# A change to a kernel

A Trainium2 kernel in raw Bass. Each change is traced through the code before it is run; then its result is given, and at the end why.

## The inputs

The reference program's inputs, by name, type and shape:

~~~text
x: float32 [8, 512, 512]
ctx_1024: float32 [8, 512, 512]
L0_attn_Wq: float32 [512, 512]
L0_attn_bq: float32 [512]
L0_attn_Wk: float32 [512, 512]
L0_attn_bk: float32 [512]
L0_attn_Wv: float32 [512, 512]
L0_attn_bv: float32 [512]
L0_attn_dist_emb: float32 [1023, 32]
L0_attn_Wo: float32 [512, 512]
L0_attn_bo: float32 [512]
L0_attn_ln_gamma: float32 [512]
L0_attn_ln_beta: float32 [512]
L0_xattn_Wq: float32 [16, 512, 64]
L0_xattn_bq: float32 [16, 64]
L0_xattn_Wk: float32 [16, 512, 64]
L0_xattn_bk: float32 [16, 64]
L0_xattn_Wv: float32 [16, 512, 64]
L0_xattn_bv: float32 [16, 64]
L0_xattn_Wo: float32 [1024, 512]
L0_xattn_bo: float32 [512]
L0_ffn_slot_query: float32 [1, 16, 512]
L0_ffn_d_Wq: float32 [512, 512]
L0_ffn_d_Wk: float32 [512, 512]
L0_ffn_d_Wv: float32 [512, 512]
L0_ffn_d_Wo: float32 [512, 512]
L0_ffn_d_bq: float32 [512]
L0_ffn_d_bk: float32 [512]
L0_ffn_d_bv: float32 [512]
L0_ffn_d_bo: float32 [512]
L0_ffn_c_Wq: float32 [512, 512]
L0_ffn_c_Wk: float32 [512, 512]
L0_ffn_c_Wv: float32 [512, 512]
L0_ffn_c_Wo: float32 [512, 512]
L0_ffn_c_bq: float32 [512]
L0_ffn_c_bk: float32 [512]
L0_ffn_c_bv: float32 [512]
L0_ffn_c_bo: float32 [512]
L0_ffn_e_ln_g: float32 [16, 512]
L0_ffn_e_ln_b: float32 [16, 512]
L0_ffn_e_W1: float32 [16, 512, 2048]
L0_ffn_e_b1: float32 [16, 2048]
L0_ffn_e_Wg: float32 [16, 512, 2048]
L0_ffn_e_bg: float32 [16, 2048]
L0_ffn_e_W2: float32 [16, 2048, 512]
L0_ffn_e_b2: float32 [16, 512]
~~~

## The kernel

This version passes the check below. Parts that the changes do not touch are left out, as marked.

~~~python
import concourse.bass as bass
from concourse import mybir
from contextlib import ExitStack
F32 = mybir.dt.float32
F32R = mybir.dt.float32r
ALU = mybir.AluOpType
ACT = mybir.ActivationFunctionType
AX = mybir.AxisListType
B, S, E = 8, 512, 512
P = 128
T4 = S // P
K4 = E // P
H = 16
D = E // H
HQ = P // D
QUADS = B * (H // HQ)
NT = HQ * T4
# ... lines 18 to 28 stand in the diff
def self_attention(nc, dr, sem):
    with ExitStack() as ctx:
        def sb(name, shape, dt=F32):
            return ctx.enter_context(nc.sbuf_tensor(name, shape, dt))
        def ps(name, shape):
            return ctx.enter_context(nc.psum_tensor(name, shape, F32))
        xT = sb("a_xT", [P, K4, S])
        wq, wk, wv = (sb(f"a_w{n}", [P, K4, E]) for n in "qkv")
        cols = sb("a_cols", [P, H // HQ, 3])
        hi = {n: sb(f"a_hi_{n}", [P, S], F32R) for n in "qk"}
        lo = {n: sb(f"a_lo_{n}", [P, S], F32R) for n in "qk"}
        qs = [sb(f"a_qs{i}", [P, HQ, S], F32R) for i in range(2)]
        ks = [sb(f"a_ks{i}", [P, HQ, S], F32R) for i in range(2)]
        eq = sb("a_eq", [P, 1024], F32R)
        ek = sb("a_ek", [P, 1024], F32R)
        emask = sb("a_emask", [P, 2])
        stage_q = [sb(f"a_stage_q{i}", [P, T4, WIN]) for i in range(2)]
        stage_k = [sb(f"a_stage_k{i}", [P, T4, WIN]) for i in range(2)]
        rq = [sb(f"a_rq{i}", [P, 2, S]) for i in range(4)]
        rk = [sb(f"a_rk{i}", [P, T4, S]) for i in range(HQ)]
        sc = [sb(f"a_sc{i}", [P, S]) for i in range(SC)]
        mx, sm, inv = (sb(f"a_{n}", [P, SC]) for n in ("mx", "sm", "inv"))
        pt = sb("a_pt", [P, HQ, T4, S])
        v = [sb(f"a_v{i}", [P, S]) for i in range(4)]
        cx = sb("a_cx", [P, S])
        ident = sb("a_ident", [P, P])
        ps_q = ps("a_ps_q", [P, 2, 512])
        ps_k = ps("a_ps_k", [P, 2, 512])
        ps_s = [ps(f"a_ps_s{i}", [P, 512]) for i in range(2)]
        ps_t = ps("a_ps_t", [P, 512])
        ps_c = ps("a_ps_c", [P, 512])
        def counts(value):
            return not isinstance(value, int) or value > 0
        def inside(g):
            return not isinstance(g, int) or 0 <= g < QUADS
        def steps(e, quad):
            for g in (-2, -1, 0):
                quad(g, g % 4)
            with e.Fori(1, QUADS - 3, 4) as g:
                for j in range(4):
                    quad(g + j, (1 + j) % 4)
            for g in range(QUADS - 3, QUADS + 1):
                quad(g, g % 4)
        def ahead(g, j, i):
            n = i + LEAD
            return g + n // NT, (j + n // NT) % 4, n % NT
        block = ctx.enter_context(nc.Block())
        @block.sync
        def _(sp):
            def settle():
                sp.sem_inc(sem["a_sp_waited"], 1)
            def write(g, j, h):
                for kind, st in (("q", stage_q), ("k", stage_k)):
                    sp.wait_ge(sem[f"a_{kind}_staged"], NT * g + T4 * h + T4)
                    settle()
                    out = dr[f"a_band_{kind}"][j % 2, h]
                    sp.dma_start(out, st[h % 2][:, :, :]).then_inc(sem[f"a_{kind}_written{h % 2}"], 16)
            def sheared(kind, j, t0, nt):
                b = dr[f"a_band_{kind}"]
                base = (j % 2 * HQ + t0 // T4) * P * T4 * WIN + t0 % T4 * WIN + P - 1
                return bass.AP(tensor=b.tensor, offset=base, ap=[[T4 * WIN - 1, P], [WIN, nt], [1, S]])
            def read(g, j, h):
                sp.wait_ge(sem[f"a_k_written{h % 2}"], 16 * (2 * g + h // 2 + 1))
                settle()
                free = NT * g + T4 * (h - 3)
                if counts(free):
                    sp.wait_ge(sem["a_summed"], free)
                    settle()
                sp.dma_start(rk[h][:, :, :], sheared("k", j, T4 * h, T4)).then_inc(sem[f"a_rk{h}"], 16)
                for half in range(2):
                    if half == 0:
                        sp.wait_ge(sem[f"a_q_written{h % 2}"], 16 * (2 * g + h // 2 + 1))
                        settle()
                    free = NT * g + T4 * (h - 2) + 2 * half + 2
                    if not (isinstance(g, int) and g == 0 and h < 2):
                        sp.wait_ge(sem["a_summed"], free)
                        settle()
                    n = 2 * (h % 2) + half
                    sp.dma_start(rq[n][:, :, :], sheared("q", j, T4 * h + 2 * half, 2)).then_inc(sem[f"a_rq{n}"], 16)
            def store(g):
                sp.wait_ge(sem["a_cx_out"], g + 1)
                settle()
                sp.dma_start(dr["a_ctxT"](g), cx[:, :]).then_inc(sem["a_stored"], 16)
            def quad(g, j):
                for h in range(HQ):
                    if inside(g + 1):
                        write(g + 1, (j + 1) % 4, h)
                    if h == 0 and inside(g):
                        read(g, j, HQ - 1)
                    elif h and inside(g + 1):
                        read(g + 1, (j + 1) % 4, h - 1)
                    if h == 0 and inside(g - 1):
                        store(g - 1)
            for k in range(K4):
                sp.dma_start(xT[:, k, :], dr["xT"](0)[:, k, :]).then_inc(sem[f"a_x_in{k}"], 16)
                sp.dma_start(wq[:, k, :], dr["a_wq"][:, k, :]).then_inc(sem["a_wq_in"], 16)
            sp.dma_start(cols[:, :, :], dr["a_cols"]).then_inc(sem["a_cols_in"], 16)
            sp.dma_start(wk[:, :, :], dr["a_wk"]).then_inc(sem["a_wk_in"], 16)
            sp.dma_start(emask[:, :], dr["emask"]).then_inc(sem["a_tables_in"], 16)
            for i, n in enumerate(["dist_rev", "dist_fwd"]):
                sp.dma_start(pt[:, i, 0:2, :].rearrange("p a b -> p (a b)"), dr[n]).then_inc(sem["a_tables_in"], 16)
            sp.dma_start(wv[:, :, :], dr["a_wv"]).then_inc(sem["a_wv_in"], 16)
            sp.dma_start(ident[:, :], dr["ident"]).then_inc(sem["a_ident_in"], 16)
            steps(sp, quad)
            sp.wait_ge(sem["a_stored"], 16 * QUADS)
        @block.tensor
        def _(pe):
            def score(g, j, i):
                h, t = i // T4, i % T4
                if t == 0:
                    pe.wait_ge(sem[f"a_rk{h}"], 16 * g + 16)
                free = NT * g + i - 1
                if counts(free):
                    pe.wait_ge(sem["a_summed"], free)
                out = ps_s[i % 2]
                pe.matmul(out[:, :], qs[j % 2][:, h, t * P:(t + 1) * P], ks[j % 2][:, h, :], start=True, stop=False)
                for r in range(T4):
                    mm = pe.matmul(out[:, r * P:(r + 1) * P], rk[h][:, r, t * P:(t + 1) * P], ident[:, :],
                                   is_transpose=True, start=False, stop=(r == T4 - 1))
                mm.then_inc(sem["a_score"], 1)
            def turn(g, i):
                n = NT * g + i
                pe.wait_ge(sem["a_normed"], n + 1)
                if counts(n):
                    pe.wait_ge(sem["a_pt_out"], n)
                for r in range(T4):
                    mm = pe.transpose(ps_t[:, r * P:(r + 1) * P], sc[i % SC][:, r * P:(r + 1) * P], ident[:, :])
                mm.then_inc(sem["a_turned"], 1)
# ... lines 157 to 163 stand in the diff
                    if counts(free):
                        pe.wait_ge(sem[f"a_{kind}_staged"], free)
                    for n in range(2):
                        mm = pe.matmul(out[:, n, 0:WIN // 2], src[j % 2][:, h, t * P:(t + 1) * P],
                                       table[:, w + n * (WIN // 2):w + (n + 1) * (WIN // 2)], start=True, stop=True)
                    mm.then_inc(sem[f"a_{kind}_band"], 1)
            def project_qk(g, j, which, k):
                if which == 0:
                    if k == 0 and inside(g - 3):
                        pe.wait_ge(sem["a_cx_out"], g - 2)
                    elif k == 0 and counts(g):
                        pe.wait_ge(sem["a_v_out"], g)
                    if j == 0:
                        pe.wait_ge(sem[f"a_x_in{k}"], 16 * (g // 4) + 16)
                elif k == 0:
                    pe.wait_ge(sem["a_lo"], 2 * g + 1)
                mm = pe.matmul(ps_c[:, :], (wq, wk)[which][:, k, j * P:(j + 1) * P], xT[:, k, :],
                               start=(k == 0), stop=(k == K4 - 1))
                if k == K4 - 1:
                    mm.then_inc(sem["a_qk_ready"], 1)
            def project_v(g, j, t):
                if t == 0:
                    pe.wait_ge(sem["a_lo"], 2 * g + 2)
                for k in range(K4):
                    mm = pe.matmul(ps_c[:, t * P:(t + 1) * P], xT[:, k, t * P:(t + 1) * P], wv[:, k, j * P:(j + 1) * P],
                                   start=(k == 0), stop=(k == K4 - 1))
                if t == T4 - 1:
# ... lines 191 to 198 stand in the diff
                                       pt[:, h, r, :], start=(r == 0), stop=(r == T4 - 1))
                mm.then_inc(sem["a_cx_ready"], 1)
            def quad(g, j):
# ... lines 202 to 226 stand in the diff
            pe.wait_ge(sem["a_ident_in"], 16)
            pe.wait_ge(sem["a_tables"], 2)
            steps(pe, quad)
        @block.scalar
        def _(act):
            def softexp(g, i):
                n = i % SC
                act.wait_ge(sem["a_summed"], NT * g + i + 1)
                act.activation(sc[n][:, :], sc[n][:, :], ACT.Exp, bias=mx[:, n:n + 1], scale=-1.0,
                               accum_out=sm[:, n:n + 1]).then_inc(sem["a_exped"], 1)
            def stage(g, j, i):
                h, t = i // T4, i % T4
                for kind, src, st in (("q", ps_q, stage_q), ("k", ps_k, stage_k)):
                    act.wait_ge(sem[f"a_{kind}_band"], NT * g + i + 1)
                    free = 16 * (2 * g + h // 2)
                    if t == 0 and counts(free):
                        act.wait_ge(sem[f"a_{kind}_written{h % 2}"], free)
                    act.activation(st[h % 2][:, t, :].rearrange("p (a n) -> p a n", a=2),
# ... lines 245 to 252 stand in the diff
                act.wait_ge(sem["a_v_ready"], g)
                for k in range(K4):
# ... lines 255 to 269 stand in the diff
        def _(dve):
            def tables():
                dve.wait_ge(sem["a_tables_in"], 48)
                top = qs[1][:, 0:2, :].rearrange("p a b -> p (a b)")
                n = 0
                for i, dst in enumerate((eq, ek)):
                    x = pt[:, i, 0:2, :].rearrange("p a b -> p (a b)")
                    rest = pt[:, i, 2:4, :].rearrange("p a b -> p (a b)")
                    mask = emask[:, i:i + 1]
                    dve.tensor_copy(top, x).then_inc(sem["a_tab"], 1)
                    dve.wait_ge(sem["a_tab"], n + 1)
                    dve.tensor_tensor(rest, x, top.bitcast(F32), ALU.subtract).then_inc(sem["a_tab"], 1)
                    dve.wait_ge(sem["a_tab"], n + 2)
                    dve.tensor_scalar(x, top.bitcast(F32), mask, None, ALU.mult).then_inc(sem["a_tab"], 1)
                    dve.wait_ge(sem["a_tab"], n + 3)
                    dve.tensor_scalar(pt[:, 2 + i, 0:2, :].rearrange("p a b -> p (a b)"), rest, mask, None, ALU.mult)\
                       .then_inc(sem["a_tab"], 1)
                    dve.wait_ge(sem["a_tab"], n + 4)
                    dve.tensor_tensor(rest, rest, pt[:, 2 + i, 0:2, :].rearrange("p a b -> p (a b)"), ALU.subtract)\
                       .then_inc(sem["a_tab"], 1)
                    dve.wait_ge(sem["a_tab"], n + 5)
                    dve.tensor_tensor(dst[:, :], x, rest, ALU.add).then_inc(sem["a_tables"], 1)
                    n += 5
# ... lines 293 to 319 stand in the diff
            def add_max(g, i):
                h, half, n = i // T4, i // 2 % 2, i % SC
                rn = 2 * (h % 2) + half
                dve.wait_ge(sem["a_score"], NT * g + i + 1)
                dve.wait_ge(sem[f"a_rq{rn}"], 16 * (2 * g + h // 2 + 1))
                free = NT * g + i + 1 - SC
                if counts(free):
                    dve.wait_ge(sem["a_turned"], free)
                dve.sem_inc(sem["a_dve_waited"], 1)
                dve.tensor_tensor_reduce(out=sc[n][:, :], in0=ps_s[i % 2][:, :], in1=rq[rn][:, i % 2, :],
                                         scale=-SCALE_A, scalar=BIG, op0=ALU.add, op1=ALU.min,
                                         accum_out=mx[:, n:n + 1]).then_inc(sem["a_summed"], 1)
            def invert(g, i):
                n = i % SC
                dve.wait_ge(sem["a_exped"], NT * g + i + 1)
                dve.reciprocal(inv[:, n:n + 1], sm[:, n:n + 1]).then_inc(sem["a_inverse"], 1)
            def pt_out(g, i):
                h, t = i // T4, i % T4
                dve.wait_ge(sem["a_turned"], NT * g + i + 1)
                if i == 0 and counts(g):
                    dve.wait_ge(sem["a_cx_ready"], g)
                dve.tensor_copy(pt[:, h, :, t * P:(t + 1) * P],
                                ps_t[:, :].rearrange("p (r n) -> p r n", r=T4)).then_inc(sem["a_pt_out"], 1)
            def cx_out(g, j):
                dve.wait_ge(sem["a_cx_ready"], g + 1)
                if counts(g):
                    dve.wait_ge(sem["a_stored"], 16 * g)
                dve.sem_inc(sem["a_dve_waited"], 1)
# ... lines 348 to 353 stand in the diff
                        invert(g, i - 1)
                    elif i == 0 and inside(g - 1):
# ... lines 356 to 373 stand in the diff
        @block.gpsimd
        def _(pool):
            def norm(g, i):
                n = i % SC
                pool.wait_ge(sem["a_inverse"], NT * g + i + 1)
# ... lines 379 to 402 stand in the diff
                    if i and inside(g):
# ... lines 404 to 416 stand in the diff
          + [f"{kind}_written{i}" for kind in "qk" for i in range(2)]]
UNITS = B * T4
EPS_ATTN, EPS = 1e-12, 1e-5
def project_norm(nc, dr, sem, z, chunks, affine):
    with ExitStack() as ctx:
        def sb(name, shape, dt=F32):
            return ctx.enter_context(nc.sbuf_tensor(z + name, shape, dt))
        def ps(name, shape):
            return ctx.enter_context(nc.psum_tensor(z + name, shape, F32))
        R = 8
        SCALES0, SHIFT, SCALES1, TURN, OUT = (1, 2, 3, 4, 5) if affine else (None, 0, 1, 2, 3)
        wo = sb("wo", [P, chunks, E])
        cT = [sb(f"cT{i}", [P, chunks, P]) for i in range(R)]
        x = [sb(f"x{i}", [P, E]) for i in range(R)]
        xb = [sb(f"xb{i}", [P, E]) for i in range(R)]
        xg = [sb(f"xg{i}", [P, E]) for i in range(R)] if affine else None
        h = [sb(f"h{i}", [P, E]) for i in range(R)]
        y = [sb(f"y{i}", [P, E]) for i in range(R)]
        yT = [sb(f"yT{i}", [P, K4, P]) for i in range(R)]
        st = [sb(f"st{i}", [P, 2, 16]) for i in range(R)]
        bo = sb("bo", [P, E])
        gamma = sb("gamma", [P, E]) if affine else None
        beta = sb("beta", [P, E]) if affine else None
        eps = sb("eps", [P, 2])
        ident = sb("ident", [P, P])
        ps_o = [ps(f"ps_o{i}", [P, 512]) for i in range(4)]
        ps_y = [ps(f"ps_y{i}", [P, 512]) for i in range(2)]
        const_in = 16 * (5 if affine else 3)
        rounds = (0, 1) if affine else (1,)
        def steps(e, step):
            for s in range(R):
                step(s, s)
            with e.Fori(R, UNITS - R, R) as s:
                for j in range(R):
                    step(s + j, j)
            for s in range(UNITS - R, UNITS + R):
                step(s, s % R)
        def has(s, lag):
            return not isinstance(s, int) or 0 <= s - lag < UNITS
        def early(s, n):
            return isinstance(s, int) and s < n
        block = ctx.enter_context(nc.Block())
        @block.sync
        def _(sp):
            def settle():
                sp.sem_inc(sem[z + "sp_waited"], 1)
            def load(u, j):
                if not early(u, R):
                    sp.wait_ge(sem[z + "projected"], u - R + 1)
                    settle()
                    sp.wait_ge(sem[z + "biased"], u - R + 1)
                    settle()
                sp.dma_start(cT[j][:, :, :], dr[z + "cT"](u)).then_inc(sem[f"{z}in{j}"], 16)
                sp.dma_start(x[j][:, :], dr[z + "x"](u)).then_inc(sem[f"{z}in{j}"], 16)
            def store(u, j):
                sp.wait_ge(sem[z + "y"], u + 1)
                settle()
                sp.dma_start(dr[z + "y"](u), y[j][:, :]).then_inc(sem[f"{z}stored{j}"], 16)
                sp.wait_ge(sem[z + "yT"], u + 1)
                settle()
                sp.dma_start(dr[z + "yT"](u), yT[j][:, :, :]).then_inc(sem[f"{z}stored{j}"], 16)
# ... lines 478 to 482 left out
            for j in range(R):
                sp.sem_inc(sem[f"{z}stored{j}"], 32)
# ... lines 485 to 494 left out
        @block.tensor
        def _(pe):
# ... lines 497 to 503 left out
            def turn(u, j):
                pe.wait_ge(sem[z + "y"], u + 1)
                if not early(u, 2):
                    pe.wait_ge(sem[z + "yT"], u - 1)
                for k in range(K4):
                    mm = pe.transpose(ps_y[j % 2][:, k * P:(k + 1) * P], y[j][:, k * P:(k + 1) * P], ident[:, :])
                mm.then_inc(sem[z + "turned"], 1)
            def step(s, j):
                if has(s, 0):
                    project(s, j)
                if has(s, TURN):
                    turn(s - TURN, (j - TURN) % R)
            pe.wait_ge(sem[z + "const_in"], const_in)
            steps(pe, step)
        @block.gpsimd
        def _(pool):
            def step(s, j):
# ... lines 521 to 527 left out
                pool.sem_inc(sem[z + "pool_waited"], 1)
# ... lines 529 to 535 left out
        @block.vector
        def _(dve):
            def stats(u, j, r):
# ... lines 539 to 541 left out
                dve.sem_inc(sem[z + "dve_waited"], 1)
# ... lines 543 to 557 left out
            def shift(u, j):
                dve.wait_ge(sem[z + "normed"], u + 1)
# ... lines 560 to 585 left out
        @block.scalar
        def _(act):
# ... lines 588 to 591 left out
            def norm(u, j, r):
                act.wait_ge(sem[f"{z}scales{r}"], u + 1)
                dst, done = (h[j], "normed") if r == 0 else (y[j], "y")
                if r == 1:
                    act.wait_ge(sem[f"{z}stored{j}"], (u - j) * (32 // R) + 32)
                act.activation(dst[:, :], h[j][:, :], ACT.Identity, bias=st[j][:, r, 10:11],
# ... lines 598 to 609 left out
def norm_sems(z):
    return [z + n for n in ["sp_waited", "pool_waited", "dve_waited", "const_in", "projected", "biased", "biased_h", "y", "yT",
                            "summed", "turned", "shifted", "scaled", "normed", "eps", "bn0", "bn1",
# ... lines 613 to 622 left out
def cross_attention(nc, dr, sem):
    with ExitStack() as ctx:
        def sb(name, shape, dt=F32):
            return ctx.enter_context(nc.sbuf_tensor(name, shape, dt))
        def ps(name, shape):
            return ctx.enter_context(nc.psum_tensor(name, shape, F32))
# ... lines 629 to 651 left out
        block = ctx.enter_context(nc.Block())
        @block.sync
        def _(sp):
            def settle():
                sp.sem_inc(sem["b_sp_waited"], 1)
# ... lines 657 to 676 left out
            for i in range(2):
                sp.sem_inc(sem[f"b_stored{i}"], 16)
# ... lines 679 to 695 left out
        @block.tensor
        def _(pe):
            def unit(n, par, u):
                if u == 0:
                    pe.wait_ge(sem[f"b_in{par}"], (n - par) * 56 + 112)
                if u in (0, 2):
                    if not (isinstance(n, int) and n == 0):
                        pe.wait_ge(sem["b_qk_out"], 3 * n - (1 if u == 0 else 0))
                if u == 4 and not (isinstance(n, int) and n == 0):
                    pe.wait_ge(sem["b_v_out"], n)
                if u < 4:
                    i, name, src = (0, "q", xT) if u < 2 else (1, "k", cT)
                    for k in (2 * (u % 2), 2 * (u % 2) + 1):
                        mm = pe.matmul(ps_p[:, i, :], w[name][par][:, k, :], src[par][:, k, :],
# ... lines 710 to 719 left out
            def score(n, par, i):
# ... lines 721 to 723 left out
                if not (isinstance(n, int) and n == 0 and i < 2):
# ... lines 725 to 727 left out
            def turn(n, i):
                pe.wait_ge(sem["b_normed"], NP * n + i + 1)
                if not (isinstance(n, int) and n == 0 and i < 2):
                    pe.wait_ge(sem["b_pt_out"], NP * n + i - 1)
                for r in range(i % T4 + 1):
                    mm = pe.transpose(ps_t[i % 2][:, r * P:(r + 1) * P], sc[i][:, r * P:(r + 1) * P], ident[:, :])
                mm.then_inc(sem["b_turned"], 1)
            def context(n, par):
                pe.wait_ge(sem["b_pt_out"], NP * n + NP)
                for r in range(T4):
                    for h in range(2):
                        mm = pe.matmul(ps_c[KD * h:KD * (h + 1), r * P:S], v[par][:, r, KD * h:KD * (h + 1)],
                                       pt[par][:, h, r, r * P:S], start=(r == 0), stop=(r == T4 - 1))
                mm.then_inc(sem["b_cx_ready"], 1)
            def pe_pair(n, par, first=False, last=False):
                for i in range(NP):
                    score(n, par, i)
                    if i == LAG and not first:
                        context(n - 1, 1 - par)
                    if i < 6 and not last:
                        unit(n + 1, 1 - par, i)
                    if i >= LAG:
                        turn(n, i - LAG)
                    elif not first:
                        turn(n - 1, NP + i - LAG)
# ... lines 753 to 760 left out
            for i in range(NP - LAG, NP):
                turn(PAIRS - 1, i)
            context(PAIRS - 1, 1)
        @block.scalar
        def _(act):
            def q_out(n, par):
                act.wait_ge(sem["b_q_ready"], n + 1)
                for h in range(2):
                    r = slice(KD * h, KD * (h + 1))
# ... lines 770 to 795 left out
        @block.vector
        def _(dve):
            def v_out(n, par):
# ... lines 799 to 802 left out
            def add_max(n, i):
                c = S - width(i)
                dve.wait_ge(sem["b_score"], NP * n + i + 1)
                if not (isinstance(n, int) and n == 0):
                    dve.wait_ge(sem["b_turned"], NP * (n - 1) + i + 1)
                dve.sem_inc(sem["b_dve_waited"], 1)
# ... lines 809 to 814 left out
            def pt_out(n, par, i):
                h, t = i // T4, i % T4
                dve.wait_ge(sem["b_turned"], NP * n + i + 1)
                dve.tensor_copy(pt[par][:, h, 0:t + 1, t * P:(t + 1) * P],
                                ps_t[i % 2][:, 0:width(i)].rearrange("p (r n) -> p r n", n=P))\
                   .then_inc(sem["b_pt_out"], 1)
            def cx_out(n, par):
                dve.wait_ge(sem["b_cx_ready"], n + 1)
                dve.wait_ge(sem[f"b_stored{par}"], (n - par) * 8 + 16)
                dve.tensor_copy(cx[par][:, :], ps_c[:, :]).then_inc(sem["b_cx_out"], 1)
            def dve_pair(n, par, first=False, last=False):
                for i in range(NP):
# ... lines 827 to 829 left out
                    if i >= LAG:
                        pt_out(n, par, i - LAG)
                    elif not first:
                        pt_out(n - 1, 1 - par, NP + i - LAG)
                    if i == LAG + 1 and not first:
                        cx_out(n - 1, 1 - par)
                    if i == NP - 1 and not last:
                        v_out(n + 1, 1 - par)
# ... lines 838 to 841 left out
            v_out(0, 0)
# ... lines 843 to 847 left out
            for i in range(NP - LAG, NP):
                pt_out(PAIRS - 1, 1, i)
            cx_out(PAIRS - 1, 1)
        @block.gpsimd
        def _(pool):
            def norm(n, i):
                pool.wait_ge(sem["b_inverse"], NP * n + i + 1)
                pool.sem_inc(sem["b_pool_waited"], 1)
# ... lines 856 to 866 left out
SCALE_F = float(D) ** -0.5
# ... lines 868 to 875 left out
def inside(s, lag, n):
    return not isinstance(s, int) or 0 <= s - lag < n
def early(s, n):
    return isinstance(s, int) and s < n
def slot_attention(nc, dr, sem):
    with ExitStack() as ctx:
        def sb(name, shape, dt=F32):
            return ctx.enter_context(nc.sbuf_tensor("c_" + name, shape, dt))
        def ps(name, shape):
            return ctx.enter_context(nc.psum_tensor("c_" + name, shape, F32))
# ... lines 886 to 891 left out
        qd = sb("qd", [P, K4, HQ, NS])
# ... lines 893 to 910 left out
        block = ctx.enter_context(nc.Block())
        @block.sync
        def _(sp):
            def settle():
                sp.sem_inc(sem["c_sp_waited"], 1)
# ... lines 916 to 932 left out
        @block.tensor
        def _(pe):
# ... lines 935 to 943 left out
            def turn(b, j):
                pe.wait_ge(sem["c_probs"], 2 * b + 2)
                if not early(b, 1):
                    pe.wait_ge(sem["c_pt"], 2 * b)
                for t in range(2):
                    for r in range(T4):
                        mm = pe.transpose(ps_t[:, t, r * P:(r + 1) * P], sc[j][:, t, r * P:(r + 1) * P], ident[:, :])
                    mm.then_inc(sem["c_turned"], 1)
# ... lines 952 to 978 left out
            def step(s, j):
                if inside(s, 1, B):
                    turn(s - 1, 1 - j)
# ... lines 982 to 987 left out
            for m in range(K4):
                for k in range(K4):
                    for hh in range(HQ):
                        c = HQ * m + hh
                        mm = pe.matmul(ps_a[D * hh:D * (hh + 1), 0, m * SB:(m + 1) * SB], wv[:, k, c * D:(c + 1) * D],
# ... lines 993 to 1003 left out
        @block.vector
        def _(dve):
# ... lines 1006 to 1015 left out
            for m in range(K4):
                for hh in range(HQ):
                    r = slice(D * hh, D * (hh + 1))
# ... lines 1019 to 1024 left out
            dve.sem_inc(sem["c_a"], 1)
# ... lines 1026 to 1071 left out
        @block.scalar
        def _(act):
            def pt_out(b):
                for t in range(2):
                    act.wait_ge(sem["c_turned"], 2 * b + t + 1)
                    if not early(b, 1):
                        act.wait_ge(sem["c_mixed"], b)
                    act.activation(pt[:, :, t * P:(t + 1) * P], ps_t[:, t, :].rearrange("p (r n) -> p r n", r=T4),
                                   ACT.Copy).then_inc(sem["c_pt"], 1)
            def step(b, j):
                if inside(b, 1, B):
                    pt_out(b - 1)
# ... lines 1084 to 1099 left out
def experts(nc, dr, sem):
    with ExitStack() as ctx:
        def sb(name, shape, dt=F32):
            return ctx.enter_context(nc.sbuf_tensor("d_" + name, shape, dt))
        def ps(name, shape):
            return ctx.enter_context(nc.psum_tensor("d_" + name, shape, F32))
# ... lines 1106 to 1120 left out
        block = ctx.enter_context(nc.Block())
        @block.sync
        def _(sp):
            def settle():
                sp.sem_inc(sem["d_sp_waited"], 1)
# ... lines 1126 to 1142 left out
        @block.tensor
        def _(pe):
            def step(e, j):
                pe.wait_ge(sem["d_hs"], e + 1)
                for i, w in enumerate((w1, wg)):
# ... lines 1148 to 1172 left out
        @block.vector
        def _(dve):
# ... lines 1175 to 1208 left out
        @block.scalar
        def _(act):
# ... lines 1211 to 1220 left out
        @block.gpsimd
        def _(pool):
            def step(e, j):
                pool.wait_ge(sem["d_y"], e + 1)
                pool.sem_inc(sem["d_pool_waited"], 1)
# ... lines 1226 to 1232 left out
def slots_to_tokens(nc, dr, sem):
    with ExitStack() as ctx:
        def sb(name, shape, dt=F32):
            return ctx.enter_context(nc.sbuf_tensor("e_" + name, shape, dt))
        def ps(name, shape):
            return ctx.enter_context(nc.psum_tensor("e_" + name, shape, F32))
# ... lines 1239 to 1244 left out
        kd, vd = (sb(n, [P, K4, B, HQ, NS]) for n in ("kd", "vd"))
        bq = sb("bq", [P, K4, P])
        a = sb("a", [P, K4, B, K4, HQ * NS])
        cb = sb("cb", [P, B, K4, HQ * NS])
# ... lines 1249 to 1261 left out
        block = ctx.enter_context(nc.Block())
        @block.sync
        def _(sp):
            def settle():
                sp.sem_inc(sem["e_sp_waited"], 1)
# ... lines 1267 to 1283 left out
            for j in range(2):
                sp.sem_inc(sem[f"e_stored{j}"], 16)
# ... lines 1286 to 1295 left out
        @block.tensor
        def _(pe):
# ... lines 1298 to 1303 left out
            for i, w in enumerate((wk, wv)):
# ... lines 1305 to 1309 left out
            for r, (kind, n, m) in enumerate(rounds):
                if r == 0:
                    pe.wait_ge(sem["e_kd"], 2 + HQ * K4)
                elif kind == "cb":
                    pe.wait_ge(sem["e_bq"], K4)
                elif kind == "vo" and n == 0:
                    pe.wait_ge(sem["e_kd"], 2 + 2 * HQ * K4)
                if r >= 2:
                    pe.wait_ge(sem[f"e_folded{r % 2}"], r // 2)
                for i in range(2):
                    if kind == "a":
                        mm = pe.matmul(ps_o[r % 2][:, i, :], wqT[:, m + i, n * P:(n + 1) * P],
                                       kd[:, m + i, :, :, :].rearrange("p b h s -> p (b h s)"), start=True, stop=True)
                    elif kind == "cb":
# ... lines 1324 to 1341 left out
            def turn(b, j):
                pe.wait_ge(sem["e_probs"], b + 1)
                if not early(b, 1):
                    pe.wait_ge(sem["e_pt"], b)
                for i in range(2):
                    for t in range(T4):
                        mm = pe.transpose(ps_t[:, i, t * P:(t + 1) * P], sc[j][:, t, i * P:(i + 1) * P], ident[:, :])
                mm.then_inc(sem["e_turned"], 1)
# ... lines 1350 to 1358 left out
            def step(s, j):
                if inside(s, 1, B):
                    turn(s - 1, 1 - j)
# ... lines 1362 to 1368 left out
        def fold_out(e, parity, copy):
            for r, (kind, n, m) in enumerate(rounds):
# ... lines 1371 to 1373 left out
                src = ps_o[parity][:, :, :]
                if kind == "vo":
                    ins = copy(vo[:, n, :, :], src)
                else:
                    dst = a[:, n, :, m:m + 2, :] if kind == "a" else cb[:, :, m:m + 2, :]
                    for i in range(2):
                        ins = copy(dst[:, :, i, :], src[:, i, :].rearrange("p (b n) -> p b n", b=B))
                ins.then_inc(sem[f"e_folded{parity}"], 1)
        @block.vector
        def _(dve):
# ... lines 1384 to 1395 left out
            for i, dst in enumerate((kd, vd)):
                dve.wait_ge(sem["e_kv_ready"], i + 1)
                for m in range(K4):
                    for hh in range(HQ):
                        r = slice(D * hh, D * (hh + 1))
                        dve.tensor_scalar(dst[r, m, :, hh, :],
# ... lines 1402 to 1440 left out
            def norm_scales(b, j):
                dve.wait_ge(sem["e_bn"], b + 1)
                dve.sem_inc(sem["e_dve_waited"], 1)
# ... lines 1444 to 1464 left out
        @block.gpsimd
        def _(pool):
# ... lines 1467 to 1474 left out
        @block.scalar
        def _(act):
# ... lines 1477 to 1498 left out
E_SEMS = ["e_" + n for n in ["sp_waited", "dve_waited", "scored", "xb", "in0", "in1", "normed", "stored0", "stored1",
# ... lines 1500 to 1523 left out
def attention_views(nc, t, x1T):
# ... lines 1525 to 1531 left out
    ctx1, ctx2 = scratch("ctx1", (QUADS, P, S)), scratch("ctx2", (PAIRS, P, S))
    x1, x2, x2T = (scratch(n, (B, S, E)) for n in ("x1", "x2", "x2T"))
    whole = lambda ap: ap.rearrange("(b m) p s -> b (m p) s", b=B)
    dr = {
        "ident": t["ident"], "emask": t["emask"], "dist_rev": t["dist_rev"], "dist_fwd": t["dist_fwd"],
        "xT": batch(t["xT"], QUADS // B), "a_cols": t["a_cols"],
        "a_band_q": scratch("band_q", (2, HQ, P, T4, WIN)),
        "a_band_k": scratch("band_k", (2, HQ, P, T4, WIN)), "a_ctxT": lambda q: ctx1[q],
# ... lines 1540 to 1568 left out
def kernel(**inputs):
# ... lines 1570 to 1582 left out
    a["a_cols"] = c(np.stack([i[f"L0_attn_b{n}"].reshape(-1, P) for n in "qkv"]).transpose(2, 1, 0))
    a["b_bqk"] = c(np.stack([i[f"L0_xattn_b{n}"].reshape(-1, P) for n in "qk"], axis=2))
# ... lines 1585 to 1588 left out
    for n, rows in (("dist_fwd", table), ("dist_rev", table[::-1])):
        d = np.zeros((1024, D), np.float32)
        d[:1023] = rows
        a[n] = c(np.tile(d.T, (4, 1)))
    block = np.arange(P) // D
    a["emask"] = c(np.stack([block < 2, block % 2 == 0], axis=1).astype(np.float32))
# ... lines 1595 to 1602 left out
    for z in "dc":
        a[z + "_cols"] = c(np.stack([i[f"L0_ffn_{z}_b{n}"].reshape(4, P) for n in "qkv"]).transpose(2, 0, 1))
# ... lines 1605 to 1609 left out
    a["e_bias"] = c(np.stack([i["L0_ffn_e_b1"], i["L0_ffn_e_bg"]], axis=1)
                    .reshape(NS, 2, FQ, 4, P).transpose(4, 0, 1, 3, 2).reshape(P, NS, 2, FC))
    t = {n: nc.dram_tensor(f"in_{n}", x.shape, mybir.dt.from_np(x.dtype), kind="ExternalInput").ap() for n, x in a.items()}
    out = nc.dram_tensor("out0", (B, S, E), F32, kind="ExternalOutput").ap()
# ... lines 1614 to 1616 left out
~~~

## The check

Each version is built for the chip and then run in the instruction-level simulator with its race detector on. The run must end, and the outputs must be finite and agree with the reference within bounds. A version can fail by a data race, a semaphore race, a deadlock, NaN or inf, wrong values, a read of memory that it has not written, or a refusal by the build. The simulator fills memory that was never written with NaN and refuses most reads of bytes that still belong to an earlier tile. The race detector takes semaphore waits and drains, with what follows from them, as order. Queue order serves between TensorE's matmuls and transposes, except in the row-tile case below; on another engine it does not order a compute instruction's write after an earlier compute instruction's read, whatever the distance. It also counts as data races, when nothing orders them, two engines on one PSUM bank and 32-partition quadrant, reads included; two matmuls from different row tiles of one tiling mode into one bank and quadrant; and two Pool instructions in which different Q7 cores both read or both write the same 16 partitions, the cores being counted from each operand's start partition. A wait on an engine's compute instruction covers its earlier compute instructions. Most reads of SBUF or PSUM bytes last written under another tensor's name are refused, padding included.

## Change 1, to the kernel above

~~~diff
--- before.py
+++ after.py
@@ -18,11 +18,13 @@
 SC = 4
 LAG_A = 3
 LEAD = 13
-Q_AT, K_AT, HI_AT = [5, 6, 7, 8], [10, 11, 12, 13], [9, 14]
-V_AT, V_OUT_AT, LOAD_AT = ({0: [1], 1: [2, 3]}, {15: [0]}), 2, 2
-STACK_AT = {}
-for part in range(16):
-    STACK_AT.setdefault(15 + part * 10 // 16, []).append((part // 4, part % 4))
+Q_AT, K_AT, HI_AT = [6, 7, 8, 9], [11, 12, 13, 14], [10, 15]
+V_AT, V_OUT_AT, LOAD_AT, CX_OUT_AT = {0: [0], 1: [1, 2], 2: [3]}, 2, 3, 5
+STACKS = [(0, 0), (0, 1), (0, 2), (0, 3), (1, 0), (1, 1), (1, 2), (1, 3), (2, 0), (2, 1), (2, 2), (3, 0), (2, 3), (3, 1),
+          (3, 2), (3, 3)]
+STACK_TICKS = [0, 0, 1, 1, 2, 3, 4, 5, 6, 7, 8, 8, 9, 9, 10, 11]
+STACKED = [max(n for n, (head, _) in enumerate(STACKS) if head == h) + 1 for h in range(4)]
+Q_STACKED = max(n for n, (_, part) in enumerate(STACKS) if part < 2) + 1
 WIN = 640
 SCALE_A = float(D) ** -0.5
 BIG = 3.0e38
@@ -157,7 +159,8 @@
             def bands(g, j, i):
                 h, t = i // T4, i % T4
                 if t == 0:
-                    pe.wait_ge(sem["a_stacked"], HQ * g + h + 1)
+                    pe.wait_ge(sem["a_hi_stacked"], NT * g + STACKED[h])
+                    pe.wait_ge(sem["a_lo_stacked"], NT * g + STACKED[h])
                 w = 384 - P * t
                 for kind, src, table, out in (("q", qs, eq, ps_q), ("k", ks, ek, ps_k)):
                     free = NT * g + i
@@ -191,8 +194,8 @@
                     mm.then_inc(sem["a_v_ready"], 1)
             def context(g, j):
                 pe.wait_ge(sem["a_pt_out"], NT * g + NT)
-                v_out = g + 3 if inside(g + 2) else QUADS
-                pe.wait_ge(sem["a_v_out"], v_out)
+                if inside(g + 2):
+                    pe.wait_ge(sem["a_v_out"], g + 3)
                 for r in range(T4):
                     for h in range(HQ):
                         mm = pe.matmul(ps_c[D * h:D * (h + 1), :], v[j][:, r * P + D * h:r * P + D * (h + 1)],
@@ -202,25 +205,23 @@
                 for i in range(NT):
                     if inside(g):
                         score(g, j, i)
-                    if i >= LAG_A and inside(g):
-                        turn(g, i - LAG_A)
-                    elif i < LAG_A and inside(g - 1):
-                        turn(g - 1, NT + i - LAG_A)
-                    if i in V_AT[0] and inside(g + 1):
-                        for t in V_AT[0][i]:
+                    if inside(g + 1):
+                        for t in V_AT.get(i, []):
                             project_v(g + 1, (j + 1) % 4, t)
                     n = ahead(g, j, i)
                     if inside(n[0]):
                         bands(*n)
-                    if i == LAG_A and inside(g - 1):
-                        context(g - 1, (j - 1) % 4)
                     if inside(g + 2):
                         if i in Q_AT:
                             project_qk(g + 2, (j + 2) % 4, 0, Q_AT.index(i))
                         if i in K_AT:
                             project_qk(g + 2, (j + 2) % 4, 1, K_AT.index(i))
-                        for t in V_AT[1].get(i, []):
-                            project_v(g + 2, (j + 2) % 4, t)
+                    if i == LAG_A and inside(g - 1):
+                        context(g - 1, (j - 1) % 4)
+                    if i >= LAG_A and inside(g):
+                        turn(g, i - LAG_A)
+                    elif i < LAG_A and inside(g - 1):
+                        turn(g - 1, NT + i - LAG_A)
             pe.wait_ge(sem["a_wq_in"], 16 * K4)
             pe.wait_ge(sem["a_wk_in"], 16)
             pe.wait_ge(sem["a_wv_in"], 16)
@@ -245,8 +246,9 @@
                                    src[:, :, 0:WIN // 2], ACT.Copy).then_inc(sem[f"a_{kind}_staged"], 1)
             def high(g, j, which):
                 act.wait_ge(sem["a_qk_ready"], 2 * g + which + 1)
-                if which == 0 and counts(HQ * g):
-                    act.wait_ge(sem["a_stacked"], HQ * g)
+                free = NT * (g - 1) + (Q_STACKED, NT)[which]
+                if counts(free):
+                    act.wait_ge(sem["a_hi_stacked"], free)
                 act.activation(hi["qk"[which]][:, :], ps_c[:, :], ACT.Identity, bias=cols[:, j, which:which + 1])\
                    .then_inc(sem["a_hi"], 1)
             def load_x(g):
@@ -255,15 +257,15 @@
                     act.dma_start(xT[:, k, :], dr["xT"](g)[:, k, :]).then_inc(sem[f"a_x_in{k}"], 16)
             def quad(g, j):
                 for i in range(NT):
+                    if i in HI_AT and inside(g + 2):
+                        high(g + 2, (j + 2) % 4, HI_AT.index(i))
+                    if i == LOAD_AT and j == 2 and inside(g + 2) and not (isinstance(g, int) and g < 0):
+                        load_x(g + 2)
                     if inside(g):
                         softexp(g, i)
                     n = ahead(g, j, i)
                     if inside(n[0]):
                         stage(*n)
-                    if i == LOAD_AT and j == 2 and inside(g + 2) and not (isinstance(g, int) and g < 0):
-                        load_x(g + 2)
-                    if i in HI_AT and inside(g + 2):
-                        high(g + 2, (j + 2) % 4, HI_AT.index(i))
             act.wait_ge(sem["a_cols_in"], 16)
             steps(act, quad)
         @block.vector
@@ -293,27 +295,18 @@
             def low(g, j, which):
                 n = "qk"[which]
                 dve.wait_ge(sem["a_hi"], 2 * g + which + 1)
-                if which == 0 and counts(HQ * g):
-                    dve.wait_ge(sem["a_stacked"], HQ * g)
                 dve.scalar_tensor_tensor(lo[n][:, :], ps_c[:, :], cols[:, j, which:which + 1], hi[n][:, :].bitcast(F32),
                                          ALU.add, ALU.subtract).then_inc(sem["a_lo"], 1)
-            def stack(g, j, h, part):
-                r = slice(D * h, D * (h + 1))
-                q_, k_ = qs[j % 2], ks[j % 2]
-                if part == 0:
+            def stack(g, j, n):
+                h, part = STACKS[n]
+                if n == 0:
                     dve.wait_ge(sem["a_lo"], 2 * g + 2)
-                    free = NT * (g - 2) + T4 * h + T4
-                    if counts(free):
-                        dve.wait_ge(sem["a_score"], free)
-                    dve.tensor_copy(q_[D:2 * D, h, :], lo["q"][r, :].bitcast(F32)).then_inc(sem["a_q_lo"], 1)
-                elif part < 3:
-                    b = D * (part + 1)
-                    dve.tensor_copy(k_[b:b + D, h, :], lo["k"][r, :].bitcast(F32)).then_inc(sem["a_k_lo"], 1)
-                else:
-                    dve.wait_ge(sem["a_q_lo"], HQ * g + h + 1)
-                    dve.wait_ge(sem["a_hi_stacked"], 3 * (HQ * g + h + 1))
-                    dve.wait_ge(sem["a_k_lo"], 2 * (HQ * g + h + 1))
-                    dve.tensor_copy(q_[2 * D:P, h, :], q_[0:2 * D, h, :].bitcast(F32)).then_inc(sem["a_stacked"], 1)
+                free = NT * (g - 2) + T4 * h + T4
+                if part == 0 and counts(free):
+                    dve.wait_ge(sem["a_score"], free)
+                dst, kind, block = ((qs, "q", 1), (qs, "q", 3), (ks, "k", 2), (ks, "k", 3))[part]
+                dve.tensor_copy(dst[j % 2][D * block:D * block + D, h, :], lo[kind][D * h:D * h + D, :].bitcast(F32))\
+                   .then_inc(sem["a_lo_stacked"], 1)
             def v_out(g, j):
                 dve.wait_ge(sem["a_v_ready"], g + 1)
                 dve.tensor_copy(v[j][:, :], ps_c[:, :]).then_inc(sem["a_v_out"], 1)
@@ -348,6 +341,12 @@
                 dve.tensor_scalar(cx[:, :], ps_c[:, :], cols[:, j, 2:3], None, ALU.add).then_inc(sem["a_cx_out"], 1)
             def quad(g, j):
                 for i in range(NT):
+                    if i > LAG_A and inside(g):
+                        pt_out(g, i - LAG_A - 1)
+                    elif i <= LAG_A and inside(g - 1):
+                        pt_out(g - 1, NT + i - LAG_A - 1)
+                    if i == CX_OUT_AT and inside(g - 1):
+                        cx_out(g - 1, (j - 1) % 4)
                     if inside(g):
                         add_max(g, i)
                     if i and inside(g):
@@ -356,18 +355,12 @@
                         invert(g - 1, NT - 1)
                     if i == V_OUT_AT and inside(g + 1):
                         v_out(g + 1, (j + 1) % 4)
-                    if i == LAG_A and inside(g - 1):
-                        cx_out(g - 1, (j - 1) % 4)
-                    if i >= LAG_A and inside(g):
-                        pt_out(g, i - LAG_A)
-                    elif i < LAG_A and inside(g - 1):
-                        pt_out(g - 1, NT + i - LAG_A)
                     if i in HI_AT and inside(g + 2):
                         low(g + 2, (j + 2) % 4, HI_AT.index(i))
-                    for back in range(2):
-                        if inside(g + 2 - back):
-                            for h, part in STACK_AT.get(i + NT * back, []):
-                                stack(g + 2 - back, (j + 2 - back) % 4, h, part)
+                    if inside(g + 1):
+                        for n in range(NT):
+                            if STACK_TICKS[n] == i:
+                                stack(g + 1, (j + 1) % 4, n)
             dve.wait_ge(sem["a_cols_in"], 16)
             tables()
             steps(dve, quad)
@@ -379,24 +372,22 @@
                 pool.sem_inc(sem["a_pool_waited"], 1)
                 pool.tensor_scalar(sc[n][:, :], sc[n][:, :], inv[:, n:n + 1], None, ALU.mult)\
                     .then_inc(sem["a_normed"], 1)
-            def stack(g, j, h, part, normed):
-                if part == 3:
-                    return
+            def stack(g, j, n, normed):
+                h, part = STACKS[n]
                 if counts(normed):
                     pool.wait_ge(sem["a_normed"], normed)
                     pool.sem_inc(sem["a_pool_waited"], 1)
-                if part == 0:
+                if n == 0:
                     pool.wait_ge(sem["a_hi"], 2 * g + 2)
                     pool.sem_inc(sem["a_pool_waited"], 1)
-                    free = NT * (g - 2) + T4 * h + T4
-                    if counts(free):
-                        pool.wait_ge(sem["a_score"], free)
-                        pool.sem_inc(sem["a_pool_waited"], 1)
-                r = slice(D * h, D * (h + 1))
-                dst, src = ((qs, hi["q"]), (ks, hi["k"]), (ks, hi["k"]))[part]
-                b = D * (part == 2)
-                pool.tensor_copy(dst[j % 2][b:b + D, h, :], src[r, :].bitcast(F32)).then_inc(sem["a_hi_stacked"], 1)
-                pool.wait_ge(sem["a_hi_stacked"], 3 * (HQ * g + h) + part + 1)
+                free = NT * (g - 2) + T4 * h + T4
+                if part == 0 and counts(free):
+                    pool.wait_ge(sem["a_score"], free)
+                    pool.sem_inc(sem["a_pool_waited"], 1)
+                dst, kind, block = ((qs, "q", 0), (qs, "q", 2), (ks, "k", 0), (ks, "k", 1))[part]
+                pool.tensor_copy(dst[j % 2][D * block:D * block + D, h, :], hi[kind][D * h:D * h + D, :].bitcast(F32))\
+                    .then_inc(sem["a_hi_stacked"], 1)
+                pool.wait_ge(sem["a_hi_stacked"], NT * g + n + 1)
                 pool.sem_inc(sem["a_pool_waited"], 1)
             def quad(g, j):
                 for i in range(NT):
@@ -404,13 +395,13 @@
                         norm(g, i - 1)
                     elif i == 0 and inside(g - 1):
                         norm(g - 1, NT - 1)
-                    for back in range(2):
-                        if inside(g + 2 - back):
-                            for h, part in STACK_AT.get(i + NT * back, []):
-                                stack(g + 2 - back, (j + 2 - back) % 4, h, part, NT * g + i)
+                    if inside(g + 1):
+                        for n in range(NT):
+                            if STACK_TICKS[n] == i:
+                                stack(g + 1, (j + 1) % 4, n, NT * g + i)
             steps(pool, quad)
 A_SEMS = ["a_" + n for n in ["dve_waited", "pool_waited", "sp_waited", "wq_in", "wk_in", "wv_in", "cols_in", "tables_in",
-                             "ident_in", "hi_stacked", "q_lo", "k_lo", "stacked", "q_staged", "k_staged", "cx_out",
+                             "ident_in", "hi_stacked", "lo_stacked", "q_staged", "k_staged", "cx_out",
                              "stored", "qk_ready", "v_ready", "q_band", "k_band", "summed", "score", "normed", "pt_out",
                              "turned", "cx_ready", "tables", "tab", "hi", "lo", "exped", "inverse", "v_out"]
           + [f"x_in{i}" for i in range(4)] + [f"rk{i}" for i in range(4)] + [f"rq{i}" for i in range(4)]
~~~

### Trace

1. The hunks, in order.
- Constants: `Q_AT` 6–9, `K_AT` 11–14, `HI_AT` 10 and 15, V at ticks 0–2, `LOAD_AT` 3, `CX_OUT_AT` 5; new `STACKS`, `STACK_TICKS`, `STACKED`, `Q_STACKED`.
- `bands`: waits on `a_hi_stacked` and `a_lo_stacked` replace `a_stacked`.
- `context`: the `a_v_out` wait is dropped for quads 30 and 31; `ps_c`, `v`.
- PE `quad`: order becomes score, V, bands, Q/K, context, turn.
- `high`: waits on `a_hi_stacked` before writing `hi`.
- ACT `quad`: `high` and `load_x` move to the head of the tick; `xT`.
- DVE `low` loses its `a_stacked` wait; `stack` makes four copies from `lo` per head, counted on `a_lo_stacked`.
- DVE `quad`: `pt_out` one tick later, `cx_out` at tick 5, stacks for quad g+1.
- Pool `stack` and `quad`: four copies from `hi` per head.
- `A_SEMS`: `lo_stacked` added, three names removed.

2. Constants. NT = 16, QUADS = 32. The last index of head 0 is 3, of head 1 is 7, of head 2 is 12, of head 3 is 15, so `STACKED` = [4, 8, 13, 16]. The last entry with part < 2 is (3, 1) at index 13, so `Q_STACKED` = 14. Each engine makes 16 copies a quad, which fits `NT * g + n + 1`. Entry 13 runs at tick 9, entry 14 at tick 10, entry 15 at tick 11.

3. Layout. Pool writes q blocks 0 and 2 and k blocks 0 and 1 from `hi`. DVE writes q blocks 1 and 3 and k blocks 2 and 3 from `lo`. So q is hi, lo, hi, lo and k is hi, hi, lo, lo, and all four cross products appear. All 128 partitions of each head are written before `bands` reads them. The operands are SBUF slices of 32 partitions that start at multiples of 32. Each Pool copy is followed by a wait on its own increment, and each waits on `a_normed` for the `norm` before it, so each copy is ordered with the Pool instructions before and after it.

4. Can `bands` starve? With LEAD = 13, heads 0 to 3 of quad g+1 begin at ticks 3, 7, 11 and 15. They need counts 4, 8, 13 and 16, which are reached at ticks 1, 5, 9 and 11. Every wait looks back in time. The overwrite of `qs[j % 2]` waits `a_score >= NT*(g-2) + 4h + 4` at part 0, and part 0 comes first for every head. Pool's first write to `qs[1]` follows `a_hi >= 4`, which follows PE's `a_tables` wait, so the scratch use in `tables` is over.

5. `ps_c` in quad g. V(g+1) waits `a_lo >= 2(g+1)+2`. `v_out(g+1)` waits `a_v_ready` and brings `a_v_out` to g+2, which `context(g-1)` asks for. `cx_out(g-1)` brings `a_cx_out` to g, and `project_qk(g+2)` asks for g. K waits `a_lo`, and `low` waits `a_hi`, so ACT and DVE take the bank in turn. At the tail, `context(30)` waits `a_pt_out >= 496`. That is `pt_out(30,15)` at DVE tick 3 of quad 31, which covers the earlier `v_out(31)` and `cx_out(29)`. `context(31)` likewise covers `cx_out(30)`. The dropped wait costs nothing.

6. A cycle between `turn` and `pt_out`? `turn(g,i-3)` at PE tick i needs `pt_out(g,i-4)`, first in DVE tick i, which needs the turn of PE tick i-1. `context` at tick 3 needs `pt_out(g-1,15)` at DVE tick 3, fed by the turn at PE tick 2. `pt_out(g,0)` at tick 4 waits for that context. The chain only moves forward. `load_x(g+2)` at tick 3 waits `a_v_ready >= g+2`, given at PE tick 2 after all PE reads of the old `xT`.

7. `high`. For q it waits `a_hi_stacked >= 16(g-1)+14`, which is Pool's entry 13, the last read of `hi["q"]`. For k it waits for 16g. DVE's read of `hi` in the previous `low` is covered through PE's `a_lo` waits. The writes to `hi` are ordered.

8. The removed wait in `low`. `low(g,j,0)` writes all of `lo["q"]`. DVE's `stack` for quad g-1 reads `lo[kind][D * h:D * h + D, :]`. The old line `dve.wait_ge(sem["a_stacked"], HQ * g)` ordered this write after those reads. Both accesses are on DVE, where the check gives a write after a read no order from the queue. Does any other chain supply one?

First trip, quad −1. Entry 11 at tick 8 and entry 13 at tick 9 read `lo["q"][96:128]`; entries 8 and 9 read rows 64:96. `low(1,·,0)` at tick 10 waits only `a_hi >= 3`. That increment comes from `high(1,·,0)`, which waits on two things:
- `a_qk_ready >= 3`, from PE tick 9. By then PE has waited `a_lo_stacked >= 8` at tick 7 and `a_v_out >= 1`. The wait for 13 comes at tick 11.
- `a_hi_stacked >= 14`, from Pool. In quad −1 Pool waits only on `a_hi` and on its own count, because `normed` and `free` are not positive.

ACT's earlier `stage` waits reach PE's bands up to tick 9, which carry the same count of 8. DVE itself runs no `add_max`, `invert` or `pt_out` in quad −1, and it never waits on `a_lo_stacked`. So the reads of entries 8, 9, 11 and 13 are unordered with the write in `low(1,·,0)`. This is a write-after-read race on `a_lo_q`.

9. A middle trip, g = 5, tick 10. `pt_out(5,6)` waits for `turn(5,6)`, which waited for `pt_out(5,5)` at the head of DVE tick 9; that covers stacks through tick 8. `invert(5,9)` reaches `add_max(5,9)` through `softexp`. Pool's entry 13 reaches `invert(5,8)`. Both stand before the stacks of tick 9. Entry 13 stays uncovered, so the race recurs in every quad up to g = 29.

10. The k side. In quad −1, `low(1,·,1)` at tick 15 follows PE tick 14, which knows `a_lo_stacked >= 13` and `a_lo >= 3`. The latter is `low(1,·,0)`, which precedes entries 14 and 15 in DVE order. Their reads of `lo["k"][96:128]` are therefore unordered with the write as well. In middle quads the `a_summed` waits of `score` cover them.

11. Weighing. The counts, the layout, `ps_c` and `xT` close, and no deadlock was found. Quad −2 has no earlier reader of `lo`. The first fault met is at tick 10 of quad −1: `low` rewrites `lo["q"]` with no semaphore path from DVE's own copies of it. The order is missing on every schedule. The k-side fault at tick 15 comes second. The run should stop with a data race.

Verdict before the run: it fails with a data race (chance of passing: 7 in 100).

### Result

The version failed with a data race.

~~~text
RaceCondition: Single-core race (core 0)
WRITE(a_lo_q) without proper synchronization with prior op READ(a_lo_q) which is DVE instruction #25, but this WRITE is only synchronized with DVE instructions through #23.
Prior Instruction I-5036 : DVE TensorCopy out=[dt.float32r@a_qs0_set+197632:[[2048, 32], [1, 512]]] in=[dt.float32@a_lo_q_set+32768:[[512, 32], [1, 512]]]  update:S[a_lo_stacked]++1
Current Instruction I-5042 : DVE TensorScalarPtr wait:S[a_hi]>=3 out=[dt.float32r@a_lo_q_set:[[512, 128], [1, 512]]] in=[dt.float32@a_ps_c_set:[[512, 128], [1, 512]], dt.float32@a_cols_set+3:[[12, 128], [1, 1]], dt.float32@a_hi_q_set:[[512, 128], [1, 512]]] op0=AluOpType.add reverse0=False op1=AluOpType.subtract reverse1=False apply_transpose=False is_tensor_scalar_addr=False is_scalar_tensor_tensor=True is_tensor_tensor_scan=False negate_second_output=False  update:S[a_lo]++1
~~~

## Trying a fix

Step 8 found this fault: I-5036, DVE #25, is entry 9, block 3 of head 2 in `a_qs0`, reading `a_lo_q` from row 64; I-5042 is `low(1, ·, 0)`, ordered only through #23. A wait on `a_lo_stacked` in `low` must cover step 10's k side too.

~~~diff
--- before.py
+++ after.py
@@ -296,4 +296,7 @@
                 n = "qk"[which]
                 dve.wait_ge(sem["a_hi"], 2 * g + which + 1)
+                free = NT * (g - 1) + (Q_STACKED, NT)[which]
+                if counts(free):
+                    dve.wait_ge(sem["a_lo_stacked"], free)
                 dve.scalar_tensor_tensor(lo[n][:, :], ps_c[:, :], cols[:, j, which:which + 1], hi[n][:, :].bitcast(F32),
                                          ALU.add, ALU.subtract).then_inc(sem["a_lo"], 1)
~~~

For q the count 16(g-1)+14 covers entry 13, the last reader of `lo["q"]`; for k, 16g covers all sixteen. DVE issues those copies by ticks 9 and 11, before `low` at ticks 10 and 15, so neither wait can block. Quad 0 skips the wait because its counts are not positive. The remaining risk is a second race hidden by the first, in `ps_c`, `hi` or the reordered tail; the printed chains there appear closed. Chance of passing: 86 in 100.

The patched version passed the check.

The pass confirms that the patched version has no race or deadlock that the check sees; it was not run on a chip. The patch cures the fault and keeps the whole change. The wait for k also orders middle quads, where step 10 finds order already. "neither wait can block" is too strong: `low` may be held until the counted copies complete, but it cannot deadlock on them.

## Why change 1 failed

The rule comes from the check: off TensorE, queue order does not order a compute instruction's write after an earlier compute instruction's read. Before the change, `dve.wait_ge(sem["a_stacked"], HQ * g)` in `low` waited for every stack of the quad before, and so protected both `lo` buffers.

Likely only the checker objects (not run). The Trainium skill, "VectorE: DVE Perf Modes", gives a model, with no vendor document behind it, in which an instruction whose output starts in another quadrant than the last SBUF output waits for all earlier Vector work. Here `low` writes from quadrant 0 after a copy into quadrant 3.

The trace in hindsight. Step 8 decided it, and it holds: it tied the deleted `a_stacked` wait to the write in `low(1,·,0)` and found that the other paths carry only `a_lo_stacked >= 8`. The reported read is among the four that the step listed.

The recurrence in step 9 and the k-side race in step 10 were not shown by a run, since the check stopped earlier; the waits of the patched version cover both. Its pass agrees with the conclusions of steps 3 to 7, including the dropped `a_v_out` wait in `context`, but only for the checker and with the added waits in place.

To carry over. When a change deletes or renames a semaphore, list each wait that goes with it. For a buffer that an engine other than TensorE both reads and later rewrites, find a path of semaphore waits or drains from every earlier read to the write, in the first quads as well as the steady loop.
